# Two layers of cross-attention and top-2 mixture-of-experts feed-forward

A Trainium2 kernel in raw Bass, and a series of changes to it. Each change is traced through the code, then its result is given.

The kernel gives each engine its own instruction stream in one block: the sync and Activation queues issue loads, the tensor engine multiplies and transposes into eight PSUM banks, and the Vector and Activation engines do the arithmetic on the results. Layer-0 attention and the routers run as `steps` over four batches with lags, and layer-1 attention runs over 16 token tiles whose score, probability and output buffers alternate in pairs. Routing ranks tokens per expert, writes their rows to a DRAM buffer sorted by expert, and maps them to 39 expert tiles of 128 rows. The feed-forward loops over those tiles, unrolled by four, with the expert's first weight matrix staged in one of four slots. All order between engines, and much of the order within one, comes from named counting semaphores.

## The inputs

The reference program's inputs, by name, type and shape:

~~~text
x: float32 [4, 512, 128]
ctx_768: float32 [4, 32, 96]
L0_xattn_Wq: float32 [128, 128]
L0_xattn_bq: float32 [128]
L0_xattn_Wk: float32 [96, 128]
L0_xattn_bk: float32 [128]
L0_xattn_Wv: float32 [96, 128]
L0_xattn_bv: float32 [128]
L0_ffn_Wg: float32 [128, 8]
L0_ffn_alpha: float32 [8]
L0_ffn_ln_w: float32 [8, 128]
L0_ffn_ln_b: float32 [8, 128]
L0_ffn_fc1_w: float32 [8, 128, 512]
L0_ffn_fc1_b: float32 [8, 512]
L0_ffn_fc2_w: float32 [8, 512, 128]
L0_ffn_fc2_b: float32 [8, 128]
L1_xattn_Wq: float32 [128, 128]
L1_xattn_bq: float32 [128]
L1_xattn_Wk: float32 [96, 128]
L1_xattn_bk: float32 [128]
L1_xattn_Wv: float32 [96, 128]
L1_xattn_bv: float32 [128]
L1_xattn_Wo: float32 [128, 128]
L1_xattn_bo: float32 [128]
L1_ffn_rw1: float32 [128, 128]
L1_ffn_rb1: float32 [128]
L1_ffn_rw2: float32 [128, 8]
L1_ffn_rb2: float32 [8]
L1_ffn_we1: float32 [8, 128, 512]
L1_ffn_be1: float32 [8, 512]
L1_ffn_we2: float32 [8, 512, 128]
L1_ffn_be2: float32 [8, 128]
~~~

## The kernel

This version passes the check below. Parts that the changes do not touch are left out, as marked.

~~~python
from contextlib import ExitStack
import concourse.bass as bass
from concourse import mybir
F32 = mybir.dt.float32
BF16 = mybir.dt.bfloat16
I32 = mybir.dt.int32
U32 = mybir.dt.uint32
ALU = mybir.AluOpType
ACT = mybir.ActivationFunctionType
AX = mybir.AxisListType
P = 128
BATCHES, SEQ, D = 4, 512, 128
TB = SEQ // P
NT = BATCHES * TB
TOKENS = BATCHES * SEQ
KEYS, CTX = 32, 96
HEADS = 16
HD = D // HEADS
GROUP = P // KEYS
E, F = 8, 512
FC = F // P
TOP = 2
EPS = 1e-5
CLAMP = 10000.0
BIG = 3.4e38
REGION = TOKENS + P
PAD_ROW = E * REGION
FFN_TILES = (TOP * TOKENS + E * (P - 1)) // P
MAP = FFN_TILES + 1
W_ROW = D + 4
AT_DEST, AT_GATE = D, D + 1
NOWHERE = 1 << 20
UNROLL = 4
LOOPS = (FFN_TILES - 2) // UNROLL
assert FFN_TILES == 39 and LOOPS == 9
R_B1, R_LNW = {0: 0, 1: E * FC}, 2 * E * FC
R_LNB = R_LNW + E
R_BQ, R_BK, R_RB1 = {0: R_LNB + E, 1: R_LNB + E + 1}, {0: R_LNB + E + 2, 1: R_LNB + E + 3}, R_LNB + E + 4
R_BV = R_RB1 + 1
N_SMALL = R_BV + 1
AT_B1, AT_B2 = F, F + FC
W_TABLE = F + FC + D
STAGED = 4
def one(i):
    return bass.ds(i, 1)
def reached(j, n):
    return not isinstance(j, int) or j >= n
def build(nc, a, out, sent, contrib):
    with ExitStack() as ctx:
        def sb(name, shape, dt=F32):
            return ctx.enter_context(nc.sbuf_tensor(name, shape, dt))
        sems = {}
        def sem(name):
            if name not in sems:
                sems[name] = ctx.enter_context(nc.semaphore(name))
            return sems[name]
        bank = [ctx.enter_context(nc.psum_tensor(f"bank{i}", [P, 512], F32)) for i in range(8)]
# ... lines 58 to 173 left out
        SCALE = [float(D) ** -0.5, float(HD) ** -0.5]
        N_SMALL_DMAS, N_BIAS_DMAS = 10, 3
        SCALED_BY = (0, 3, 6, E)
        WEIGHED = (7, 1)
        block = ctx.enter_context(nc.Block())
        def steps(*stages):
            for step in range(BATCHES + max(lag for _, lag in stages)):
                for stage, lag in stages:
                    if 0 <= step - lag < BATCHES:
                        stage(step - lag)
        def nth(l, b):
            return l * BATCHES + b + 1
        def loads_before(l, u):
            return l * len(range(u, FFN_TILES, UNROLL))
# ... lines 188 to 190 left out
        def _(sp):
            sp.dma_start(ctx_sb[:, :], a["ctx_768"].rearrange("b k c -> (b k) c")).then_inc(sem("ctx_loaded"), 16)
            sp.dma_start(x_sb[:, 0:TB, :], x_dram[:, 0:TB, :]).then_inc(sem("x_first"), 16)
            sp.dma_start(wk[0][:, :], a["L0_xattn_Wk"]).then_inc(sem("attn_loaded0"), 16)
            sp.dma_start(wv[0][:, :], a["L0_xattn_Wv"]).then_inc(sem("attn_loaded0"), 16)
            sp.dma_start(wq[0][:, :], a["L0_xattn_Wq"]).then_inc(sem("attn_loaded0"), 16)
            sp.dma_start(x_sb[:, TB:, :], x_dram[:, TB:, :]).then_inc(sem("x_rest"), 16)
            sp.dma_start(wg[:, :], a["L0_ffn_Wg"]).then_inc(sem("router_loaded0"), 16)
            sp.dma_start(alpha[:, :], a["L0_ffn_alpha"].partition_broadcast(P)).then_inc(sem("router_loaded0"), 16)
            sp.dma_start(wk[1][:, :], a["L1_xattn_Wk"]).then_inc(sem("attn_loaded1"), 16)
            sp.dma_start(wv[1][:, :], a["L1_xattn_Wv"]).then_inc(sem("attn_loaded1"), 16)
            sp.dma_start(wq[1][:, :], a["L1_xattn_Wq"]).then_inc(sem("attn_loaded1"), 16)
            sp.dma_start(wo[:, :], a["L1_xattn_Wo"]).then_inc(sem("attn_loaded1"), 16)
            for l in range(2):
                sp.dma_start(table[l][:, :, 0:F], w1_dram[l].rearrange("e d f -> d e f")).then_inc(sem(f"w1_loaded{l}"), 16)
                sp.dma_start(w2[l][:, :, :, :], w2_dram[l].rearrange("e (c p) d -> p e c d", p=P)).then_inc(sem(f"w2_loaded{l}"), 16)
                sp.dma_start(table[l][:, :, AT_B2:], b2_dram[l].rearrange("e d -> (e d)").partition_broadcast(P).rearrange("p (e d) -> p e d", e=E))\
                    .then_inc(sem(f"w2_loaded{l}"), 16)
            sp.dma_start(rw1[:, :], a["L1_ffn_rw1"]).then_inc(sem("router_loaded1"), 16)
            sp.dma_start(rw2[:, :], a["L1_ffn_rw2"]).then_inc(sem("router_loaded1"), 16)
            sp.dma_start(rb2[:, :], a["L1_ffn_rb2"].partition_broadcast(P)).then_inc(sem("router_loaded1"), 16)
            sp.wait_ge(sem("pad_tile_ready"), 2)
            for l in range(2):
                sp.dma_start(sent[l][PAD_ROW:PAD_ROW + P, :], pad_tile[:, :]).then_inc(sem("pad_written"), 16)
            for l in range(2):
                sp.wait_ge(sem("pad_known"), l + 1)
                for e in range(E):
# ... lines 218 to 220 left out
                sp.wait_ge(sem("pad_written"), 16 * (2 + E * (l + 1)))
                sp.wait_ge(sem("rows_sent"), 16 * TOP * NT * (l + 1))
                before = l * FFN_TILES
                def load(i, c):
                    j = UNROLL * i + c
                    if reached(j, UNROLL):
                        sp.wait_ge(sem("x_turned"), before + j - UNROLL + 1)
                        sp.wait_ge(sem("meta_ready"), before + j - UNROLL + 1)
                    r = sp.value_load(row_base[0:1, one(j)], min_val=0, max_val=PAD_ROW)
                    sp.dma_start(xs[:, c % UNROLL, :], sent[l][bass.ds(r, P), :]).then_inc(sem(f"xs_loaded_{c % UNROLL}"), 16)
# ... lines 231 to 353 left out
        def _(pe):
# ... lines 355 to 364 left out
            def setup():
                pe.wait_ge(sem("ident_ready"), 1)
                pe.wait_ge(sem("ctx_loaded"), 16)
                nc.tensor.transpose(bank[1][0:CTX, 0:P], ctx_sb[:, :], ident[:, :]).then_inc(sem("ctx_turned"), 1)
                pe.wait_ge(sem("small_loaded"), 16 * N_SMALL_DMAS)
                nc.tensor.transpose(bank[0][:, 0:N_SMALL], small_rows[:, :], ident[0:N_SMALL, 0:N_SMALL]).then_inc(sem("cols_turned"), 1)
                pe.wait_ge(sem("ctxT_ready"), 2)
                pe.wait_ge(sem("v_cleared"), 1)
                pe.wait_ge(sem("bias_loaded"), 16 * N_BIAS_DMAS)
                pe.wait_ge(sem("attn_loaded0"), 16 * 3)
                keys(0, bank[2])
                values(0, bank[3])
                pe.wait_ge(sem("cols_ready"), 1)
# ... lines 378 to 384 left out
            def project_q0(b):
                pe.wait_ge(sem("zT_copied_a"), nth(0, b))
                mm(bank[1][:, :], wq[0][:, :], zT_a[:, :], start=True, stop=True).then_inc(sem("q_done"), 1)
            def scores0(b):
                pe.wait_ge(sem("qT_copied"), nth(0, b))
# ... lines 390 to 406 left out
            def logits(l, b):
# ... lines 408 to 411 left out
                if l == 1:
                    mm(bank[0][:, :], rw1[:, :], zT_r[:, :], start=True, stop=True).then_inc(sem("router_hidden"), 1)
                    pe.wait_ge(sem("router_silu"), b + 1)
                    feat, w = hidT, rw2
# ... lines 416 to 424 left out
                for s in range(1, TB):
                    mm(rank[:, E * s:], ones_b[:, :], chosen[:, 0:E * (TB - s)], start=False, stop=False)
                mm(rank.rearrange("p (t e) -> p t e", e=E), ones_b[:, :], picked_before[:, :].unsqueeze(1).broadcast_to([P, TB, E]),
                   start=False, stop=True).then_inc(sem("rank_done"), 1)
            def count_experts(l):
                pe.wait_ge(sem("picked_summed"), nth(l, BATCHES - 1))
                pe.wait_ge(sem("rank_read"), nth(l, BATCHES - 1))
                mm(bank[6][:, 0:E], ones_b[:, :], picked_before[:, :], start=True, stop=True).then_inc(sem("counts_done"), 1)
            def prepare(b):
                if b == 0:
                    pe.wait_ge(sem("attn_loaded1"), 16 * 4)
                    pe.wait_ge(sem("ctx_mean_ready"), 1)
                    mm(bank[7][:, P:P + BATCHES], wv[1][:, :], ctx_mean[:, :], start=True, stop=True)
                    keys(1, bank[7])
                if b == 1:
                    pe.wait_ge(sem("w1_loaded0"), 16)
                    pe.wait_ge(sem("v_mean_ready"), 1)
                    for n in range(E * FC):
                        m = mm(bank[7][:, n:n + 1], table[0][:, n // FC, P * (n % FC):P * (n % FC + 1)],
                               col[:, R_LNB + n // FC:R_LNB + n // FC + 1], start=True, stop=True)
                    m.then_inc(sem("norm_bias_done"), 1)
                if b == 2:
                    pe.wait_ge(sem("b1_ready"), 1)
                    values(1, bank[7])
                if b == 3:
                    pe.wait_ge(sem("v_head_ready"), 2)
                    for n in range(BATCHES):
                        m = mm(bank[7][0:1, D * n:D * (n + 1)], v_mean[:, n:n + 1], wo[:, :], start=True, stop=True)
                    m.then_inc(sem("even_row_done"), 1)
            def ffn(l):
                before = l * FFN_TILES
                def turn_rows(i, c):
                    j, s = UNROLL * i + c, c % UNROLL
                    pe.wait_ge(sem(f"xs_loaded_{s}"), 16 * (loads_before(l, s) + i + c // UNROLL + 1))
                    if reached(j, 2):
                        pe.wait_ge(sem("xT_ready"), before + j - 1)
                    nc.tensor.transpose(bank[c % 2][:, 0:P], xs[:, s, 0:D], ident[:, :]).then_inc(sem("x_turned"), 1)
                def up(i, c):
                    j, h = UNROLL * i + c, c % 2
                    pe.wait_ge(sem("xT_ready"), before + j + 1)
                    pe.wait_ge(sem("staged"), before + j + 1)
                    if reached(j, 2):
                        pe.wait_ge(sem("hid_biased"), before + j - 1)
                    for f in range(FC):
                        m = mm(bank[2 + h][:, P * f:P * (f + 1)], staged[:, c % STAGED, P * f:P * (f + 1)], xT[:, h, :],
                               start=True, stop=True)
                    m.then_inc(sem("up_done"), 1)
                def down(i, c):
                    j, h = UNROLL * i + c, c % 2
                    e = pe.value_load(expert[0:1, one(j)], min_val=0, max_val=E - 1)
                    pe.wait_ge(sem("hid_ready"), before + j + 1)
                    if reached(j, 2):
                        pe.wait_ge(sem("y_biased"), before + j - 1)
                    for f in range(FC):
                        m = mm(bank[4 + h][:, 0:D], hid[:, h, P * f:P * (f + 1)],
                               w2[l][:, one(e), f, :].rearrange("p o d -> p (o d)"), start=(f == 0), stop=(f == FC - 1))
                    m.then_inc(sem("down_done"), 1)
                def body(i, c):
                    j = UNROLL * i + c
                    if not isinstance(j, int) or j + 1 < FFN_TILES:
                        turn_rows(i, c + 1)
                    if not isinstance(j, int) or j < FFN_TILES:
                        up(i, c)
                    if reached(j, 1):
                        down(i, c - 1)
                turn_rows(0, 0)
                for j in range(UNROLL + 1):
                    body(0, j)
                with pe.Fori(1, LOOPS) as i:
                    for c in range(1, UNROLL + 1):
                        body(i, c)
                for j in range(UNROLL * LOOPS + 1, FFN_TILES + 1):
                    body(LOOPS, j - UNROLL * LOOPS)
            def turn_a1(b):
                turn("a", 1, b, z_a, bank[0])
            def project_q1(b):
                pe.wait_ge(sem("zT_copied_a"), nth(1, b))
                mm(bank[0][:, :], wq[1][:, :], zT_a[:, :], start=True, stop=True).then_inc(sem("q_done"), 1)
            def scores1(n):
                b, t = divmod(n, TB)
                if n >= 2:
                    pe.wait_ge(sem("nan_seen"), n - 1)
                pe.wait_ge(sem("qT_copied"), nth(1, b))
                pe.wait_ge(sem("k_wide_ready"), 1)
                mm(bank[2 + n % 2][:, :], qT[:, b % 2, P * t:P * (t + 1)], k_wide[:, b, :, :].rearrange("p h k -> p (h k)"),
                   start=True, stop=True).then_inc(sem("scores_done1"), 1)
            def turn_probs1(n):
                pe.wait_ge(sem("exp_done1"), n + 1)
                for c in range(TB):
                    m = nc.tensor.transpose(bank[4 + n % 2][:, P * c:P * (c + 1)],
                                            sc[:, n % 2, GROUP * c:GROUP * (c + 1), :].rearrange("p h k -> p (h k)"), ident[:, :])
                m.then_inc(sem("p_turned1"), 1)
            def weigh(n):
                pe.wait_ge(sem("pT_copied1"), n + 1)
                if n >= 2:
                    pe.wait_ge(sem("att_ready1"), n - 1)
                w = GROUP * (HD + 1)
                for c in range(TB):
                    m = mm(bank[WEIGHED[n % 2]][:, w * c:w * (c + 1)], pT[:, n % 2, P * c:P * (c + 1)],
                           v_head[:, n // TB, GROUP * c:GROUP * (c + 1), :].rearrange("p h d -> p (h d)"), start=True, stop=True)
                m.then_inc(sem("weighed1"), 1)
            def turn_att1(b):
                pe.wait_ge(sem("att_ready1"), TB * (b + 1))
                if b >= 1:
                    pe.wait_ge(sem("attT_copied1"), b)
                for t in range(TB):
                    m = nc.tensor.transpose(bank[6][:, P * t:P * (t + 1)], att[:, b % 2, t, :], ident[:, :])
                m.then_inc(sem("att_turned1"), 1)
            def attention1():
                pe.wait_ge(sem("v_head_ready"), 2)
                turn_a1(0)
                project_q1(0)
                scores1(0)
                scores1(1)
                for n in range(NT):
                    b, t = divmod(n, TB)
                    if n + 2 < NT:
                        scores1(n + 2)
                    turn_probs1(n)
                    weigh(n)
                    if t == 0 and b + 1 < BATCHES:
                        turn_a1(b + 1)
                    if t == 1 and b + 1 < BATCHES:
                        project_q1(b + 1)
                    if t == 2 and b >= 1:
                        turn_att1(b - 1)
                pe.wait_ge(sem("nan_seen"), NT)
                mm(bank[0][:, 0:NT], ones_f[:, :], nan_seen[:, :], start=True, stop=True).then_inc(sem("nan_summed"), 1)
                turn_att1(BATCHES - 1)
            def output1(b):
                pe.wait_ge(sem("out_bias_ready"), 1)
                pe.wait_ge(sem("att_kept1"), b + 1)
                out = bank[4 - b % 2]
# ... lines 558 to 568 left out
            attention1()
            pe.wait_ge(sem("router_loaded1"), 16 * 3)
            steps((lambda b: turn_r(1, b), 1), (output1, 0), (lambda b: logits(1, b), 1), (lambda b: rank(1, b), 1))
            count_experts(1)
# ... lines 573 to 575 left out
        def _(act):
# ... lines 577 to 583 left out
            for r, n, src in small:
                act.dma_start(small_rows[r:r + n, :], src).then_inc(sem("small_loaded"), 16)
            for n, name in enumerate(["L0_xattn_bv", "L1_xattn_bv", "L1_xattn_bo"]):
                act.dma_start(bias_row[0:1, n, :], vec(a[name])).then_inc(sem("bias_loaded"), 16)
# ... lines 588 to 594 left out
            def prepare(b):
                if b == 1:
                    act.wait_ge(sem("norm_bias_done"), 1)
                if b >= 1:
                    for e in range(SCALED_BY[b - 1], SCALED_BY[b]):
                        s.activation(table[0][:, e, 0:F], table[0][:, e, 0:F], ACT.Copy, scale=col[:, R_LNW + e:R_LNW + e + 1])\
                            .then_inc(sem("w1_scaled"), 1)
                if b == 2:
                    act.wait_ge(sem("v_cleared"), 2)
                    act.wait_ge(sem("v_ready"), 2)
                    for r in range(GROUP):
                        p = slice(KEYS * r, KEYS * (r + 1))
                        m = s.copy(v_head[p, :, r::GROUP, 0:HD], bank[7][p, :].rearrange("p (b h d) -> p b h d", b=BATCHES, d=HD)[:, :, r::GROUP, :])
                    m.then_inc(sem("v_head_ready"), 1)
            def copy_zT(n, l, b, dst, src):
                act.wait_ge(sem(f"z_turned_{n}"), nth(l, b))
                s.copy(dst[:, :], src[:, :]).then_inc(sem(f"zT_copied_{n}"), 1)
            def add_bq(l, b):
                act.wait_ge(sem("q_done"), nth(l, b))
                s.activation(qT[:, b % 2, :], bank[1 - l][:, :], ACT.Identity, bias=col[:, R_BQ[l]:R_BQ[l] + 1]).then_inc(sem("qT_copied"), 1)
# ... lines 615 to 636 left out
            def ffn(l):
                before = l * FFN_TILES
                func = [ACT.Gelu_apprx_tanh, ACT.Silu][l]
                def copy_xT(i, c):
                    j, h = UNROLL * i + c, c % 2
                    act.wait_ge(sem("x_turned"), before + j + 1)
                    if reached(j, 2):
                        act.wait_ge(sem("up_done"), before + j - 1)
                    s.copy(xT[:, h, :], bank[h][:, 0:P]).then_inc(sem("xT_ready"), 1)
                def activate(i, c):
                    j, h = UNROLL * i + c, c % 2
                    act.wait_ge(sem("hid_biased"), before + j + 1)
                    s.activation(hid[:, h, :], hid[:, h, :], func).then_inc(sem("hid_ready"), 1)
                def apply_gate(i, c):
                    j, q = UNROLL * i + c, c % UNROLL
                    act.wait_ge(sem("y_biased"), before + j + 1)
                    act.wait_ge(sem("meta_ready"), before + j + 1)
                    if reached(j, UNROLL):
                        act.wait_ge(sem(f"y_sent_{q}"), 16 * (loads_before(l, q) + i + c // UNROLL))
                    s.activation(y_out[:, q, :], y_raw[:, c % 2, :], ACT.Copy, scale=meta[:, q, 1:2]).then_inc(sem("y_gated"), 1)
                def body(i, c):
                    j = UNROLL * i + c
                    if not isinstance(j, int) or j + 1 < FFN_TILES:
                        copy_xT(i, c + 1)
                    if not isinstance(j, int) or j < FFN_TILES:
                        activate(i, c)
                    if reached(j, 1):
                        apply_gate(i, c - 1)
                copy_xT(0, 0)
                for j in range(UNROLL + 1):
                    body(0, j)
                with act.Fori(1, LOOPS) as i:
                    for c in range(1, UNROLL + 1):
                        body(i, c)
                for j in range(UNROLL * LOOPS + 1, FFN_TILES + 1):
                    body(LOOPS, j - UNROLL * LOOPS)
            def load_back(l):
                for u in range(UNROLL):
                    act.wait_ge(sem(f"y_sent_{u}"), 16 * loads_before(l + 1, u))
                for b in range(BATCHES):
                    src = contrib[l][TOKENS + b * SEQ:TOKENS + (b + 1) * SEQ, :]
                    act.dma_start(back[:, b, 1, :, :], src.rearrange("(t p) d -> p t d", p=P)).then_inc(sem(f"back_{b}"), 16)
            def find_nan(n):
                act.wait_ge(sem("clipped1"), n + 1)
                if n >= 2:
                    act.wait_ge(sem("nan_seen"), n - 1)
                s.activation(nan_junk[:, n % 2, :], bank[2 + n % 2][:, :], ACT.Tanh, accum_out=nan_seen[:, n:n + 1])\
                    .then_inc(sem("nan_seen"), 1)
            def copy_attT(b):
                act.wait_ge(sem("att_turned1"), b + 1)
                s.copy(attT[:, b, :, :].rearrange("p t q -> p (t q)"), bank[6][:, :]).then_inc(sem("attT_copied1"), 1)
            def attention1():
                copy_zT("a", 1, 0, zT_a, bank[0])
                add_bq(1, 0)
                for n in range(NT):
                    b, t = divmod(n, TB)
                    find_nan(n)
                    act.wait_ge(sem("shift_done1"), n + 1)
                    s.activation(sc[:, n % 2, :, :], sc[:, n % 2, :, :], ACT.Exp).then_inc(sem("exp_done1"), 1)
                    act.wait_ge(sem("p_turned1"), n + 1)
                    s.copy(pT[:, n % 2, :], bank[4 + n % 2][:, :]).then_inc(sem("pT_copied1"), 1)
                    if t == 0 and b + 1 < BATCHES:
                        copy_zT("a", 1, b + 1, zT_a, bank[0])
                    if t == 1 and b + 1 < BATCHES:
                        add_bq(1, b + 1)
                    if t == 2 and b >= 1:
                        copy_attT(b - 1)
                copy_attT(BATCHES - 1)
# ... lines 705 to 717 left out
        def _(dve):
            v = nc.vector
            dve_steps = [0]
            def then_wait(m):
                dve_steps[0] += 1
                m.then_inc(sem("dve_step"), 1)
                dve.wait_ge(sem("dve_step"), dve_steps[0])
            def per_tile(ap, n):
                return ap.unsqueeze(2).broadcast_to([P, TB, n])
            def stats_a(l, n0, n1):
                for n in range(n0, n1):
                    m = v.bn_stats(bn[:, n, :], x_sb[:, n, :])
                then_wait(m)
                for n in range(n0, n1):
                    m = v.bn_aggr(mv[:, n, :], bn[:, n, :])
                then_wait(m)
                v.tensor_scalar(var_eps[:, n0:n1], mv[:, n0:n1, 1], EPS, None, ALU.add).then_inc(sem("var_ready_a"), 1)
            def normalise_a(l, b, powers):
                dve.wait_ge(sem("rstd_ready_a"), powers)
                for t in range(TB):
                    n = TB * b + t
                    m = v.tensor_scalar(z_a[:, t, :], x_sb[:, n, :], mv[:, n, 0:1], rstd[:, n:n + 1], ALU.subtract, ALU.mult)
                m.then_inc(sem("z_ready_a"), 1)
            def setup():
                dve.wait_ge(sem("ctx_turned"), 1)
                v.tensor_copy(ctxT[:, :], bank[1][0:CTX, 0:P]).then_inc(sem("ctxT_ready"), 1)
                v.tensor_copy(ctxT4[:, :, :, :], bank[1][0:CTX, 0:P].rearrange("c (b k) -> c b k", b=BATCHES)
                              .unsqueeze(2).broadcast_to([CTX, BATCHES, GROUP, KEYS])).then_inc(sem("ctxT_ready"), 1)
                dve.wait_ge(sem("x_first"), 16)
                stats_a(0, 0, TB)
                dve.wait_ge(sem("ctxT_ready"), 2)
                then_wait(v.tensor_reduce(ctx_mean[:, :], ctxT[:, :].rearrange("c (b k) -> c b k", b=BATCHES), AX.X, ALU.add))
                v.tensor_scalar(ctx_mean[:, :], ctx_mean[:, :], 1.0 / KEYS, None, ALU.mult).then_inc(sem("ctx_mean_ready"), 1)
                dve.wait_ge(sem("cols_turned"), 1)
                v.tensor_copy(col[:, :], bank[0][:, 0:N_SMALL]).then_inc(sem("cols_ready"), 1)
                dve.wait_ge(sem("k_ready"), 1)
                dve.wait_ge(sem("cols_ready"), 1)
                v.tensor_scalar(kT[:, 0, :], bank[2][:, 0:P], col[:, R_BK[0]:R_BK[0] + 1], SCALE[0], ALU.add, ALU.mult)\
                    .then_inc(sem("kT_ready"), 1)
                normalise_a(0, 0, 1)
                dve.wait_ge(sem("x_rest"), 16)
                stats_a(0, TB, NT)
            def prepare(b):
                if b == 0:
                    dve.wait_ge(sem("k_ready"), 2)
                    v.tensor_scalar(kT[:, 1, :], bank[7][:, 0:P], col[:, R_BK[1]:R_BK[1] + 1], SCALE[1], ALU.add, ALU.mult)\
                        .then_inc(sem("kT_ready"), 1)
                    v.tensor_scalar(v_mean[:, :], bank[7][:, P:P + BATCHES], col[:, R_BV:R_BV + 1], None, ALU.add)\
                        .then_inc(sem("v_mean_ready"), 1)
                    dve.wait_ge(sem("v_cleared"), 2)
                    for r in range(GROUP):
                        m = v.memset(v_head[KEYS * r:KEYS * (r + 1), :, r::GROUP, HD:HD + 1].rearrange("p b h o -> p b (h o)"), 1.0)
                    m.then_inc(sem("v_head_ready"), 1)
                if b == 1:
                    dve.wait_ge(sem("norm_bias_done"), 1)
                    v.tensor_copy(table[1][:, :, AT_B1:AT_B2], col[:, R_B1[1]:R_B1[1] + E * FC].rearrange("p (e c) -> p e c", e=E))
                    v.tensor_tensor(table[0][:, :, AT_B1:AT_B2], bank[7][:, 0:E * FC].rearrange("p (e c) -> p e c", e=E),
                                    col[:, R_B1[0]:R_B1[0] + E * FC].rearrange("p (e c) -> p e c", e=E), ALU.add).then_inc(sem("b1_ready"), 1)
                if b == 3:
                    dve.wait_ge(sem("even_row_done"), 1)
                    v.tensor_copy(even_row[:, :, :], bank[7][0:1, :].rearrange("o (b d) -> o b d", b=BATCHES)).then_inc(sem("even_row_ready"), 1)
            def shift_scores0(b):
                dve.wait_ge(sem("scores_done0"), b + 1)
                scores = bank[2][:, 0:TB * KEYS].rearrange("p (t k) -> p t k", k=KEYS)
                then_wait(v.tensor_reduce(top_score[:, :], scores, AX.X, ALU.max))
                v.tensor_tensor(shifted[:, :, :], scores, per_tile(top_score[:, :], KEYS), ALU.subtract).then_inc(sem("shifted0"), 1)
            def normalise_probs0(b):
                dve.wait_ge(sem("exp_done0"), b + 1)
                then_wait(v.tensor_reduce(prob_sum[:, :], shifted[:, :, :], AX.X, ALU.add))
                then_wait(v.reciprocal(prob_scale[:, :], prob_sum[:, :]))
                v.tensor_tensor(shifted[:, :, :], shifted[:, :, :], per_tile(prob_scale[:, :], KEYS), ALU.mult).then_inc(sem("probs_ready0"), 1)
            def add_attention(l, b):
                mine = x_sb[:, TB * b:TB * (b + 1), :]
# ... lines 791 to 802 left out
                m.then_inc(sem("var_ready_r"), 1)
            def normalise_r(l, b):
                dve.wait_ge(sem("rstd_ready_r"), nth(l, b))
                if l == 0:
                    v.scalar_tensor_tensor(out=shift_r[:, b, :], in0=mv_r[:, :, 0], scalar=-1.0, in1=rstd_r[:, b, 1, :],
                                           op0=ALU.mult, op1=ALU.mult)
                elif b >= 1:
                    dve.wait_ge(sem("rows_copied"), nth(1, b - 1))
                for t in range(TB):
                    m = v.tensor_scalar(z_r[:, t, :], x_sb[:, TB * b + t, :], mv_r[:, t, 0:1], rstd_r[:, b, 0, t:t + 1],
                                        ALU.subtract, ALU.mult)
                m.then_inc(sem("z_ready_r"), 1)
# ... lines 815 to 818 left out
            def pick(l, b):
# ... lines 820 to 824 left out
                else:
                    then_wait(v.tensor_tensor(logit[:, :, :], lg, rb2[:, :].unsqueeze(1).broadcast_to(bc_e), ALU.add))
                by_e = desc[:, :].unsqueeze(1).broadcast_to(bc_e)
                src = logit
                for k in range(TOP):
                    then_wait(v.tensor_reduce(best[:, k, :], src[:, :, :], AX.X, ALU.max))
                    then_wait(v.tensor_tensor(tied[:, :, :], src[:, :, :], per_tile(best[:, k, :], E), ALU.is_equal))
                    then_wait(v.tensor_tensor(tied[:, :, :], tied[:, :, :], by_e, ALU.mult))
                    then_wait(v.tensor_reduce(key[:, k, :], tied[:, :, :], AX.X, ALU.max))
                    then_wait(v.tensor_tensor(hot[:, k, :, :], by_e, per_tile(key[:, k, :], E), ALU.is_equal))
                    if k == 0:
# ... lines 836 to 840 left out
            def place(l, b):
                alphas = alpha[:, :].unsqueeze(1).broadcast_to([P, TOP * TB, E])
                if l == 0:
                    v.tensor_tensor(alpha_hot[:, :, :, :].rearrange("p k t e -> p (k t) e"), hot[:, :, :, :].rearrange("p k t e -> p (k t) e"),
                                    alphas, ALU.mult).then_inc(sem("alpha_step"), 1)
                dve.wait_ge(sem("picked_ready"), nth(l, b))
                then_wait(v.tensor_reduce(picked_now[:, :], picked[:, :, :].rearrange("p t e -> p e t"), AX.X, ALU.add))
                dve.wait_ge(sem("rank_done"), nth(l, b))
                v.tensor_tensor(row_of[:, :, :], bank[6][:, 64:64 + TB * E].rearrange("p (t e) -> p t e", e=E),
                                region_at[:, :].unsqueeze(1).broadcast_to([P, TB, E]), ALU.add).then_inc(sem("rank_read"), 1)
                v.tensor_tensor(picked_before[:, :], picked_before[:, :], picked_now[:, :], ALU.add).then_inc(sem("picked_summed"), 1)
                dve.wait_ge(sem("rank_read"), nth(l, b))
                m = v.tensor_tensor(spread[:, :, :, :], hot[:, :, :, :], row_of[:, :, :].unsqueeze(1).broadcast_to([P, TOP, TB, E]), ALU.mult)
                dve.wait_ge(sem("ratio_ready"), nth(l, b))
                then_wait(v.tensor_scalar(total[:, :], ratio[:, :], 1.0, None, ALU.add))
                v.reciprocal(gate[:, 0, :], total[:, :]).then_inc(sem("gates"), 1)
                then_wait(v.tensor_reduce(slot_f[:, :, :], spread[:, :, :, :], AX.X, ALU.add))
                v.tensor_copy(slot[:, b, :, :], slot_f[:, :, :]).then_inc(sem("slots_ready"), 1)
                dve.wait_ge(sem("gates"), 2 * nth(l, b) - 2 + 1)
                v.tensor_tensor(gate[:, 1, :], gate[:, 0, :], ratio[:, :], ALU.mult).then_inc(sem("gates"), 1)
                out = row[:, TB * b:TB * (b + 1), :, AT_GATE]
                if l == 0:
                    dve.wait_ge(sem("alpha_step"), 2 * b + 1)
                    v.tensor_reduce(alpha_of[:, :, :], alpha_hot[:, :, :, :], AX.X, ALU.add).then_inc(sem("alpha_step"), 1)
                    dve.wait_ge(sem("alpha_step"), 2 * b + 2)
                dve.wait_ge(sem("gates"), 2 * nth(l, b) - 2 + 2)
# ... lines 867 to 871 left out
            def map_tiles(l):
                by_tile = [P, MAP, E]
                dve.wait_ge(sem("counts_done"), l + 1)
                then_wait(v.tensor_copy(count[:, :], bank[6][:, 0:E]))
                v.tensor_tensor(pad_at[:, :], count[:, :], region_at[:, :], ALU.add).then_inc(sem("pad_known"), 1)
                then_wait(v.tensor_scalar(count_up[:, :], count[:, :], float(P - 1), None, ALU.add))
                then_wait(v.tensor_scalar(tiles_i[:, :], count_up[:, :], 7, None, ALU.arith_shift_right))
                then_wait(v.tensor_copy(tiles_f[:, :], tiles_i[:, :]))
                then_wait(v.tensor_tensor_scan(tiles_end[:, :], ones_f[:, 0:E], tiles_f[:, :], 0.0, ALU.mult, ALU.add))
                then_wait(v.tensor_tensor(passed[:, :, :], tiles_end[:, :].unsqueeze(1).broadcast_to(by_tile),
                                          tile_no[:, :].unsqueeze(2).broadcast_to(by_tile), ALU.is_le))
                then_wait(v.tensor_reduce(expert_f[:, :], passed[:, :, :], AX.X, ALU.add))
                then_wait(v.tensor_tensor(passed[:, :, :], passed[:, :, :], tiles_f[:, :].unsqueeze(1).broadcast_to(by_tile), ALU.mult))
                then_wait(v.tensor_reduce(first_f[:, :], passed[:, :, :], AX.X, ALU.add))
                then_wait(v.tensor_tensor(first_f[:, :], tile_no[:, :], first_f[:, :], ALU.subtract))
                then_wait(v.scalar_tensor_tensor(out=first_f[:, :], in0=expert_f[:, :], scalar=float(REGION // P), in1=first_f[:, :],
                                                 op0=ALU.mult, op1=ALU.add))
                v.tensor_scalar(row_base[:, :], first_f[:, :], float(P), float(PAD_ROW), ALU.mult, ALU.min)
                v.tensor_scalar(expert[:, :], expert_f[:, :], float(E - 1), None, ALU.min).then_inc(sem("map_ready"), 1)
                dve.wait_ge(sem("map_ready"), l + 1)
            def ffn(l):
                before = l * FFN_TILES
                def stage(i, c):
                    j = UNROLL * i + c
                    e = dve.value_load(expert[0:1, one(UNROLL * i + c)], min_val=0, max_val=E - 1)
                    if reached(j, STAGED):
                        dve.wait_ge(sem("y_biased"), before + j - STAGED + 1)
                    v.tensor_copy(staged[:, c % STAGED, :], table[l][:, one(e), :].rearrange("p o f -> p (o f)")).then_inc(sem("staged"), 1)
                def add_b1(i, c):
                    j, h = UNROLL * i + c, c % 2
                    dve.wait_ge(sem("up_done"), before + j + 1)
                    dve.wait_ge(sem("staged"), before + j + 1)
                    if reached(j, 2):
                        dve.wait_ge(sem("down_done"), before + j - 1)
                    v.tensor_tensor(hid[:, h, :].rearrange("p (f q) -> p f q", f=FC), bank[2 + h][:, :].rearrange("p (f q) -> p f q", f=FC),
                                    staged[:, c % STAGED, AT_B1:AT_B2].unsqueeze(2).broadcast_to([P, FC, P]), ALU.add)\
                        .then_inc(sem("hid_biased"), 1)
                def add_b2(i, c):
                    j, h = UNROLL * i + c, c % 2
                    dve.wait_ge(sem("down_done"), before + j + 1)
                    if reached(j, 2):
                        dve.wait_ge(sem("y_gated"), before + j - 1)
                    v.tensor_tensor(y_raw[:, h, :], bank[4 + h][:, 0:D], staged[:, c % STAGED, AT_B2:], ALU.add)\
                        .then_inc(sem("y_biased"), 1)
                def body(i, c):
                    j = UNROLL * i + c
                    if not isinstance(j, int) or j < FFN_TILES:
                        add_b1(i, c)
                    if not isinstance(j, int) or j + 2 < FFN_TILES:
                        stage(i, c + 2)
                    if reached(j, 1):
                        add_b2(i, c - 1)
                stage(0, 0)
                stage(0, 1)
                for j in range(UNROLL + 1):
                    body(0, j)
                with dve.Fori(1, LOOPS) as i:
                    for c in range(1, UNROLL + 1):
                        body(i, c)
                for j in range(UNROLL * LOOPS + 1, FFN_TILES + 1):
                    body(LOOPS, j - UNROLL * LOOPS)
# ... lines 933 to 937 left out
                v.tensor_tensor(mine, mine, back[:, b, 1, :, :], ALU.add).then_inc(sem("added"), 1)
            def attention1():
                for n in range(NT + 2):
                    h = n % 2
                    b, t = divmod(n, TB)
                    if n < NT:
                        scores = bank[2 + h][:, :].rearrange("p (h k) -> p h k", k=KEYS)
                        dve.wait_ge(sem("scores_done1"), n + 1)
                        if t == 0 and b + 1 < BATCHES:
                            normalise_a(1, b + 1, 2 + b + 2)
                        then_wait(v.tensor_reduce(max_all[:, n, :], scores, AX.X, ALU.max))
                        then_wait(v.tensor_scalar(max_clip[:, n, :], max_all[:, n, :], -CLAMP, CLAMP, ALU.max, ALU.min))
                        if n >= 2:
                            dve.wait_ge(sem("p_turned1"), n - 1)
                        v.scalar_tensor_tensor(out=sc[:, h, :, :], in0=scores, scalar=-CLAMP,
                                               in1=max_clip[:, n, :].unsqueeze(2).broadcast_to([P, HEADS, KEYS]), op0=ALU.max, op1=ALU.subtract)\
                            .then_inc(sem("clipped1"), 1)
                        dve.wait_ge(sem("clipped1"), n + 1)
                        v.tensor_scalar(sc[:, h, :, :], sc[:, h, :, :], 0.0, None, ALU.min).then_inc(sem("shift_done1"), 1)
                    if n >= 2:
                        divide(n - 2)
                    if n == NT:
                        guard_against_nan()
            def divide(n):
# ... lines 962 to 964 left out
                v.tensor_tensor(att[:, n // TB % 2, n % TB, :].rearrange("p (h d) -> p h d", d=HD), got[:, :, 0:HD],
                                head_scale[:, n % 2, :].unsqueeze(2).broadcast_to([P, HEADS, HD]), ALU.mult).then_inc(sem("att_ready1"), 1)
            def guard_against_nan():
                dve.wait_ge(sem("nan_summed"), 1)
                then_wait(v.tensor_reduce(nan_sum[:, :], bank[0][:, 0:NT], AX.X, ALU.add))
                then_wait(v.tensor_tensor(all_numbers[:, :], nan_sum[:, :], nan_sum[:, :], ALU.is_equal))
                v.tensor_scalar(keep_bits[:, :], all_numbers[:, :], -1.0, None, ALU.mult)
                then_wait(v.tensor_scalar(guard[:, :], all_numbers[:, :], -1.0, 1.0, ALU.mult, ALU.add))
                dve.wait_ge(sem("even_row_ready"), 1)
                v.scalar_tensor_tensor(out=out_bias[:, :, :], in0=even_row[:, :, :], scalar=guard[0:1, 0:1],
                                       in1=bias_row[0:1, 2:3, :].broadcast_to([1, BATCHES, D]), op0=ALU.mult, op1=ALU.add)\
                    .then_inc(sem("out_bias_ready"), 1)
            def keep_att1(b):
                dve.wait_ge(sem("attT_copied1"), b + 1)
                mine = attT[:, b, :, :].rearrange("p t q -> p (t q)").bitcast(I32)
                v.tensor_tensor(mine, mine, keep_bits[:, :].broadcast_to([P, SEQ]), ALU.bitwise_and).then_inc(sem("att_kept1"), 1)
            setup()
            v.memset(picked_before[:, :], 0.0)
            dve.wait_ge(sem("router_loaded0"), 16 * 2)
            steps((lambda b: normalise_r(0, b), 2), (lambda b: normalise_a(0, b, 2) if b else None, 0), (normalise_probs0, 1),
                  (lambda b: pick(0, b), 2), (lambda b: add_attention(0, b), 1), (shift_scores0, 0), (lambda b: place(0, b), 2),
                  (prepare, 1))
            map_tiles(0)
            dve.wait_ge(sem("b1_ready"), 1)
            dve.wait_ge(sem("w1_scaled"), E)
            dve.wait_ge(sem("w2_loaded0"), 16 * 2)
            ffn(0)
            for b in range(BATCHES):
                add_back(0, b)
                dve.wait_ge(sem("added"), 2 * nth(0, b))
# ... lines 995 to 998 left out
            attention1()
            dve.wait_ge(sem("router_loaded1"), 16 * 3)
            keep_att1(0)
            steps((lambda b: normalise_r(1, b), 1), (lambda b: keep_att1(b + 1) if b + 1 < BATCHES else None, 0),
# ... lines 1003 to 1009 left out
_INS = ['x', 'ctx_768', 'L0_xattn_Wq', 'L0_xattn_bq', 'L0_xattn_Wk', 'L0_xattn_bk', 'L0_xattn_Wv', 'L0_xattn_bv',
# ... lines 1011 to 1014 left out
def kernel(**inputs):
# ... lines 1016 to 1021 left out
    for name in _INS:
        arr = _np.ascontiguousarray(inputs[name])
        arrays[f"in_{name}"] = arr
        aps[name] = nc.dram_tensor(f"in_{name}", arr.shape, _mybir.dt.from_np(arr.dtype), kind="ExternalInput").ap()
    out = nc.dram_tensor("out_0", (BATCHES, SEQ, D), F32, kind="ExternalOutput").ap()
    sent = [nc.dram_tensor(f"sent{l}", (PAD_ROW + P, W_ROW), F32, kind="Internal").ap() for l in range(2)]
    contrib = [nc.dram_tensor(f"contrib{l}", (TOP * TOKENS, D), F32, kind="Internal").ap() for l in range(2)]
# ... lines 1029 to 1032 left out
~~~

## The check

Each version is built for the chip and then run in the instruction-level simulator with its race detector on. The run must end, and the outputs must be finite and agree with the reference within bounds. A version can fail by a data race (a PSUM bank conflict among them), a semaphore race, a deadlock, NaN or inf, wrong values, a read of memory that it has not written, or a refusal by the build. The simulator fills memory that was never written with NaN and refuses most reads of bytes that still belong to an earlier tile.

## Change 1, to the kernel above

~~~diff
--- before.py
+++ after.py
@@ -768,14 +768,17 @@
                     for r in range(GROUP):
                         m = v.memset(v_head[KEYS * r:KEYS * (r + 1), :, r::GROUP, HD:HD + 1].rearrange("p b h o -> p b (h o)"), 1.0)
                     m.then_inc(sem("v_head_ready"), 1)
-                if b == 1:
-                    dve.wait_ge(sem("norm_bias_done"), 1)
                     v.tensor_copy(table[1][:, :, AT_B1:AT_B2], col[:, R_B1[1]:R_B1[1] + E * FC].rearrange("p (e c) -> p e c", e=E))
-                    v.tensor_tensor(table[0][:, :, AT_B1:AT_B2], bank[7][:, 0:E * FC].rearrange("p (e c) -> p e c", e=E),
-                                    col[:, R_B1[0]:R_B1[0] + E * FC].rearrange("p (e c) -> p e c", e=E), ALU.add).then_inc(sem("b1_ready"), 1)
-                if b == 3:
-                    dve.wait_ge(sem("even_row_done"), 1)
-                    v.tensor_copy(even_row[:, :, :], bank[7][0:1, :].rearrange("o (b d) -> o b d", b=BATCHES)).then_inc(sem("even_row_ready"), 1)
+            def finish_preparing():
+                dve.wait_ge(sem("norm_bias_done"), BATCHES)
+                v.tensor_tensor(table[0][:, :, AT_B1:AT_B2], bank[7][:, 0:E * FC].rearrange("p (e c) -> p e c", e=E),
+                                col[:, R_B1[0]:R_B1[0] + E * FC].rearrange("p (e c) -> p e c", e=E), ALU.add).then_inc(sem("b1_ready"), 1)
+                dve.wait_ge(sem("even_row_done"), 1)
+                v.tensor_copy(even_row[:, :, :], bank[1][0:1, :].rearrange("o (b d) -> o b d", b=BATCHES)).then_inc(sem("even_row_ready"), 1)
+            def stats_rest(b):
+                if b == 0:
+                    dve.wait_ge(sem("x_rest"), 16)
+                    stats_a(0, TB, NT)
             def shift_scores0(b):
                 dve.wait_ge(sem("scores_done0"), b + 1)
                 scores = bank[2][:, 0:TB * KEYS].rearrange("p (t k) -> p t k", k=KEYS)
@@ -981,10 +984,11 @@
             setup()
             v.memset(picked_before[:, :], 0.0)
             dve.wait_ge(sem("router_loaded0"), 16 * 2)
-            steps((lambda b: normalise_r(0, b), 2), (lambda b: normalise_a(0, b, 2) if b else None, 0), (normalise_probs0, 1),
+            steps((lambda b: normalise_r(0, b), 2), (lambda b: normalise_a(0, b, 2) if b else None, 0), (stats_rest, 0), (normalise_probs0, 1),
                   (lambda b: pick(0, b), 2), (lambda b: add_attention(0, b), 1), (shift_scores0, 0), (lambda b: place(0, b), 2),
                   (prepare, 1))
             map_tiles(0)
+            finish_preparing()
             dve.wait_ge(sem("b1_ready"), 1)
             dve.wait_ge(sem("w1_scaled"), E)
             dve.wait_ge(sem("w2_loaded0"), 16 * 2)
~~~

The change moves the `b1_ready` and `even_row` work from the Vector `prepare` into `finish_preparing` after `map_tiles(0)`, reads `even_row` from `bank[1]`, and adds `stats_rest` to the steps. Two things are to be checked: whether the row that `prepare` on the tensor side computes for `even_row` lies in `bank[1]`, and whether `norm_bias_done` reaches `BATCHES` without the tensor side first needing `b1_ready`.

The tensor-side `prepare` with `b == 3` runs `mm(bank[7][0:1, D * n:D * (n + 1)], v_mean[:, n:n + 1], wo[:, :], start=True, stop=True)`, so the row lies in `bank[7]`, not in `bank[1]`, which `project_q0` fills. `norm_bias_done` gets one increment, on the last matmul of `b == 1`, while `finish_preparing` waits for 4. The tensor side's `b == 2` needs `b1_ready`, which stands behind that wait. Both places are wrong, yet both come later in the Vector queue than step 0.

`setup` still ends with `stats_a(0, TB, NT)`, and `stats_rest(0)` calls it a second time in step 0. Each call writes `var_eps[:, n0:n1]` and raises `var_ready_a`; the reader on the other engine answers through `rstd_ready_a`. Between the two calls the Vector waits on `router_loaded0`, `x_rest` and its own `dve_step`. Its only earlier wait on the answer is `normalise_a(0, 0, 1)`, whose count of 1 belongs to columns 0 to 3. The second write of columns 4 to 15 is unordered against the read of the first: a data race on `var_eps`.

Verdict: it fails with a data race.

Result: the version failed with a data race.

~~~text
RaceCondition: Single-core race (core 0)
WRITE(var_eps) without proper synchronization with prior op READ(var_eps) which is Pool instruction #22, but this WRITE is only synchronized with Pool instructions through #11.
Prior Instruction I-770 :  PL TensorTensor wait:S[var_ready_a]>=2 out=[dt.float32@rstd_set+4:[[16, 128], [1, 12]]] in=[dt.float32@var_eps_set+4:[[16, 128], [1, 12]], dt.float32@minus_half_set:[[16, 128], [1, 12]]] op=AluOpType.pow  update:S[rstd_ready_a]++1
[cut]
~~~

## Change 2, to the kernel above

~~~diff
--- before.py
+++ after.py
@@ -428,7 +428,6 @@
                    start=False, stop=True).then_inc(sem("rank_done"), 1)
             def count_experts(l):
                 pe.wait_ge(sem("picked_summed"), nth(l, BATCHES - 1))
-                pe.wait_ge(sem("rank_read"), nth(l, BATCHES - 1))
                 mm(bank[6][:, 0:E], ones_b[:, :], picked_before[:, :], start=True, stop=True).then_inc(sem("counts_done"), 1)
             def prepare(b):
                 if b == 0:
~~~

The change removes the tensor engine's wait on `rank_read` in `count_experts`, so its matmul into `bank[6]` follows the wait on `picked_summed` alone. Two things are to be checked: whether `picked_summed` at `nth(l, BATCHES - 1)` implies that the last `row_of` read of `bank[6]` has finished, and whether `picked_before` holds the sum over all batches when that matmul reads it.

In `place` the add that reads `bank[6][:, 64:64 + TB * E]` into `row_of` is followed directly by the add into `picked_before`, which carries `then_inc(sem("picked_summed"), 1)`. The PSUM page of the Trainium skill gives VectorE a strict FIFO queue and has an engine-attached increment fire on completion. A batch's increment therefore comes after that batch's bank read. `nth(l, BATCHES - 1)` is 4 for layer 0 and 8 for layer 1, with one increment per `place`, so the wait ends only after the fourth read of the layer. The matmul into `bank[6][:, 0:E]` meets no `row_of` read still in flight.

The same count settles the operand. Each `place` adds `picked_now` to `picked_before` once, and `picked_summed` rises when that add is complete. Four adds per layer have landed when the matmul reads `picked_before`. Its consumer, `map_tiles`, waits on `counts_done` at `l + 1` before it copies `bank[6][:, 0:E]`, so the order holds on both sides of the matmul.

Verdict: it passes the check.

Result: the version passed the check.

## Change 3, to the kernel above

~~~diff
--- before.py
+++ after.py
@@ -197,18 +197,17 @@
             sp.dma_start(x_sb[:, TB:, :], x_dram[:, TB:, :]).then_inc(sem("x_rest"), 16)
             sp.dma_start(wg[:, :], a["L0_ffn_Wg"]).then_inc(sem("router_loaded0"), 16)
             sp.dma_start(alpha[:, :], a["L0_ffn_alpha"].partition_broadcast(P)).then_inc(sem("router_loaded0"), 16)
-            sp.dma_start(wk[1][:, :], a["L1_xattn_Wk"]).then_inc(sem("attn_loaded1"), 16)
-            sp.dma_start(wv[1][:, :], a["L1_xattn_Wv"]).then_inc(sem("attn_loaded1"), 16)
-            sp.dma_start(wq[1][:, :], a["L1_xattn_Wq"]).then_inc(sem("attn_loaded1"), 16)
-            sp.dma_start(wo[:, :], a["L1_xattn_Wo"]).then_inc(sem("attn_loaded1"), 16)
+            for n, name in enumerate(["Wk", "Wv", "Wq", "Wo"]):
+                sp.dma_start([wk[1], wv[1], wq[1], wo][n][:, :], a[f"L1_xattn_{name}"]).then_inc(sem("attn_loaded1"), 16)
+            sp.dma_start(rw1[:, :], a["L1_ffn_rw1"]).then_inc(sem("router_loaded1"), 16)
+            sp.dma_start(rw2[:, :], a["L1_ffn_rw2"]).then_inc(sem("router_loaded1"), 16)
+            sp.dma_start(rb2[:, :], a["L1_ffn_rb2"].partition_broadcast(P)).then_inc(sem("router_loaded1"), 16)
+            sp.wait_ge(sem("small_loaded"), 16 * N_SMALL_DMAS)
             for l in range(2):
                 sp.dma_start(table[l][:, :, 0:F], w1_dram[l].rearrange("e d f -> d e f")).then_inc(sem(f"w1_loaded{l}"), 16)
                 sp.dma_start(w2[l][:, :, :, :], w2_dram[l].rearrange("e (c p) d -> p e c d", p=P)).then_inc(sem(f"w2_loaded{l}"), 16)
                 sp.dma_start(table[l][:, :, AT_B2:], b2_dram[l].rearrange("e d -> (e d)").partition_broadcast(P).rearrange("p (e d) -> p e d", e=E))\
                     .then_inc(sem(f"w2_loaded{l}"), 16)
-            sp.dma_start(rw1[:, :], a["L1_ffn_rw1"]).then_inc(sem("router_loaded1"), 16)
-            sp.dma_start(rw2[:, :], a["L1_ffn_rw2"]).then_inc(sem("router_loaded1"), 16)
-            sp.dma_start(rb2[:, :], a["L1_ffn_rb2"].partition_broadcast(P)).then_inc(sem("router_loaded1"), 16)
             sp.wait_ge(sem("pad_tile_ready"), 2)
             for l in range(2):
                 sp.dma_start(sent[l][PAD_ROW:PAD_ROW + P, :], pad_tile[:, :]).then_inc(sem("pad_written"), 16)
~~~

The change issues the `rw1`, `rw2` and `rb2` loads before the expert weights, folds four layer-1 loads into a loop, and makes the sync queue wait on `small_loaded`. Two things are to be checked: whether `small_loaded` reaches `16 * N_SMALL_DMAS` without needing any load queued behind that wait, and whether `attn_loaded1` and `router_loaded1` still count the same transfers that their waiters expect.

`small_loaded` is raised by `act.dma_start(small_rows[r:r + n, :], src).then_inc(sem("small_loaded"), 16)`, on the Activation queue, in a loop that holds no wait. With `N_SMALL_DMAS` at 10 the target is 160. The tensor engine's `setup` waits for the same 160 before `prepare(1)` waits on `w1_loaded0`, and the Vector asks for `w2_loaded0` only after `map_tiles(0)`. The weights queued behind the new sync wait are first needed after that count, so the wait closes no circle.

The loop pairs `Wk`, `Wv`, `Wq`, `Wo` with `wk[1]`, `wv[1]`, `wq[1]`, `wo`: four transfers, 64 in all, matched by `16 * 4` in `prepare(0)`. `rw1`, `rw2` and `rb2` give `router_loaded1` 48, matched by `16 * 3` on the tensor and Vector queues. Each waiter asks for the full sum, so the order of issue does not matter.

The delayed table loads fill columns `0:F` and `AT_B2:`. The Vector `prepare` writes `AT_B1:AT_B2`, columns 512 to 515, so their bytes stay disjoint.

Verdict: it passes the check.

Result: the version passed the check.

## Change 4, to the kernel above

~~~diff
--- before.py
+++ after.py
@@ -892,10 +892,7 @@
             def ffn(l):
                 before = l * FFN_TILES
                 def stage(i, c):
-                    j = UNROLL * i + c
                     e = dve.value_load(expert[0:1, one(UNROLL * i + c)], min_val=0, max_val=E - 1)
-                    if reached(j, STAGED):
-                        dve.wait_ge(sem("y_biased"), before + j - STAGED + 1)
                     v.tensor_copy(staged[:, c % STAGED, :], table[l][:, one(e), :].rearrange("p o f -> p (o f)")).then_inc(sem("staged"), 1)
                 def add_b1(i, c):
                     j, h = UNROLL * i + c, c % 2
@@ -941,10 +938,10 @@
                     h = n % 2
                     b, t = divmod(n, TB)
                     if n < NT:
+                        if t == 0 and b >= 1:
+                            normalise_a(1, b, 2 + b + 1)
                         scores = bank[2 + h][:, :].rearrange("p (h k) -> p h k", k=KEYS)
                         dve.wait_ge(sem("scores_done1"), n + 1)
-                        if t == 0 and b + 1 < BATCHES:
-                            normalise_a(1, b + 1, 2 + b + 2)
                         then_wait(v.tensor_reduce(max_all[:, n, :], scores, AX.X, ALU.max))
                         then_wait(v.tensor_scalar(max_clip[:, n, :], max_all[:, n, :], -CLAMP, CLAMP, ALU.max, ALU.min))
                         if n >= 2:
~~~

The change drops the `y_biased` wait in `stage` and makes the Vector `attention1` normalise each batch at that batch's own first tile rather than one batch ahead. Two things are to be checked: whether every read of a `staged` slot precedes its overwrite without that wait, and whether `normalise_a` for batch `b + 1` can run before the tensor engine blocks in `turn_a1(b + 1)`.

`body(j)` calls `add_b1(j)`, then `stage` for tile `j + 2`, which fills slot `(j + 2) % 4`, the slot of tile `j - 2`. That tile's last reader is `add_b2(j - 2)`, issued in `body(j - 1)` after `stage(j + 1)`. By then the Vector has waited for `up_done` of tile `j`; `up(j)` waited on `staged` for tile `j`, which proves Vector work through `stage(j)` in `body(j - 2)`. The `down_done` wait reaches back only to `add_b1(j - 2)`. At `j = 2`, `add_b2(0)` is three instructions past `stage(2)`, so its read of slot 0 is unordered against the overwrite: a data race on `staged`. The detector does not take program order in the Vector queue as that proof.

In `attention1` the tensor engine issues `scores1(0)` to `scores1(2)`, then needs `z_a` in `turn_a1(1)`. The Vector reaches `normalise_a(1, 1, 4)` only after `scores_done1` is 4, and `scores1(3)` stands behind that turn. This circle is a deadlock, but it follows `ffn(0)`, where the race is met first.

Verdict: it fails with a data race.

Result: the version failed with a data race.

~~~text
RaceCondition: Single-core race (core 0)
WRITE(staged) without proper synchronization with prior op READ(staged) which is DVE instruction #275, but this WRITE is only synchronized with DVE instructions through #272.
Prior Instruction I-4106 : DVE TensorTensor wait:S[down_done]>=1 out=[dt.float32@y_raw_set:[[256, 128], [1, 128]]] in=[dt.float32@bank4_set:[[512, 128], [1, 128]], dt.float32@staged_set+516:[[2576, 128], [1, 128]]] op=AluOpType.add  update:S[y_biased]++1
Current Instruction I-4120 : DVE TensorCopy out=[dt.float32@staged_set:[[2576, 128], [1, 644]]] in=[dt.float32@table0_set:R[DVE_tmp_4125][[5152, 128], [1, 644]]]  update:S[staged]++1
~~~

## Change 5, to the kernel above

~~~diff
--- before.py
+++ after.py
@@ -541,13 +541,15 @@
                     if n + 2 < NT:
                         scores1(n + 2)
                     turn_probs1(n)
-                    weigh(n)
+                    if n >= 1:
+                        weigh(n - 1)
                     if t == 0 and b + 1 < BATCHES:
                         turn_a1(b + 1)
                     if t == 1 and b + 1 < BATCHES:
                         project_q1(b + 1)
                     if t == 2 and b >= 1:
                         turn_att1(b - 1)
+                weigh(NT - 1)
                 pe.wait_ge(sem("nan_seen"), NT)
                 mm(bank[0][:, 0:NT], ones_f[:, :], nan_seen[:, :], start=True, stop=True).then_inc(sem("nan_summed"), 1)
                 turn_att1(BATCHES - 1)
~~~

The change makes the tensor engine's `attention1` run `weigh` one tile later, after the next tile's `turn_probs1`, with the last `weigh` after the loop. Two things are to be checked: whether `turn_probs1(n)` overwrites `bank[4 + n % 2]` only after `pT_copied1` covers tile `n - 2`, and whether `weigh(n - 2)` has read its `pT` slot before the copy for tile `n` refills it.

Iteration `n - 1` of the tensor loop now ends its tile work with `weigh(n - 2)`, whose `pe.wait_ge(sem("pT_copied1"), n + 1)` asks for `n - 1` copies. `turn_probs1(n)` is issued after that wait, so the Activation copy out of `bank[4 + n % 2]` for tile `n - 2` is complete before the bank is written again.

The copy for tile `n` into `pT[:, n % 2, :]` waits for `p_turned1` at `n + 1`, raised by the last transpose of `turn_probs1(n)`. The four matmuls of `weigh(n - 2)` precede it in the queue, and the TensorE page of the Trainium skill says that matmuls start and complete in program order; a transpose is one of them. The slot has been read when the refill begins.

The counts close too: the loop runs 15 weighs and the last follows it, 16 for `NT`. `weigh(n)` needs `att_ready1` at `n - 1`, so the last needs 14, which `divide(13)` supplies in Vector iteration 15. That iteration precedes the Vector's wait on `nan_summed`. Inside the loop `weigh(n - 2)` now follows `turn_probs1(n - 1)`, which needs Vector work up to `shift_done1` of iteration `n - 1`; `divide(n - 2)` comes later, in iteration `n`, so no circle forms.

Verdict: it passes the check.

Result: the version passed the check.
